# A change to a kernel

A Trainium2 kernel in raw Bass. Each change is traced through the code before it is run; then its result is given, and at the end why.

## The inputs

From the reference program:

~~~python
kernel_name = 'mk_cond_seq_d1_seqx_r4_389f8b'
_drawn_inputs = setup_inputs
def setup_inputs(seed: int=0):
    np.random.seed(seed)
    _w = jnp.asarray
    def _rec_inputs():
        import jax
        import jax.numpy as jnp
        _rk = jax.random.key(seed)
        x = -0.0003929 + 0.9999 * jax.random.normal(jax.random.fold_in(_rk, 1), (32, 256, 256), jnp.float32)
        _lenS = 256 - jax.random.randint(jax.random.fold_in(_rk, 7), (32,), 0, max(1, 256 // 4) + 1, jnp.int32)
        _lenS2 = 256 - jax.random.randint(jax.random.fold_in(_rk, 8), (32,), 0, max(1, 256 // 4) + 1, jnp.int32)
        cond_256 = -0.0209273 + 1.04763 * jax.random.normal(jax.random.fold_in(_rk, 11), (32, 64), jnp.float32)
        return (x, cond_256)
    x, cond_256 = _rec_inputs()
    def _L0_cond_setup():
        import jax, jax.numpy as jnp
        import numpy as np
        EPS = 1e-06
        def act_quant(x):
            scale = 127.0 / jnp.clip(jnp.max(jnp.abs(x), axis=-1, keepdims=True), 1e-05, None)
            return jnp.clip(jnp.round(x * scale), -128.0, 127.0) / scale
        def weight_quant(w):
            scale = 1.0 / jnp.clip(jnp.mean(jnp.abs(w)), 1e-05, None)
            return jnp.clip(jnp.round(w * scale), -1.0, 1.0) / scale
        key = jax.random.key(seed)
        k0, k1, k2, k3, k4 = jax.random.split(key, 5)
        B, S, D, FF, C = (4, 1024, 256, 1024, 64)
        return {'x': jax.random.normal(k0, (B, S, D), jnp.float32), 'cond': jax.random.normal(k1, (B, C), jnp.float32), 'norm_w': jax.random.normal(k2, (D, C), jnp.float32) * 0.02, 'up_w': jax.random.normal(k3, (2 * FF, D), jnp.float32) * 0.02, 'down_w': jax.random.normal(k4, (D, FF), jnp.float32) * 0.02}
    _L0_cond_all = _L0_cond_setup()
    _L0_cond_in = {k: v for k, v in _L0_cond_all.items() if k in ('norm_w', 'up_w', 'down_w')}
    del _L0_cond_all
    return {'x': x, 'cond_256': cond_256, 'L0_cond_norm_w': _L0_cond_in['norm_w'], 'L0_cond_up_w': _L0_cond_in['up_w'], 'L0_cond_down_w': _L0_cond_in['down_w']}
def setup_inputs(seed=0):
    import zlib
    import numpy as np
    out = dict(_drawn_inputs(seed))
    spreads = {}
    factors = {'cond_256': 8.0, 'L0_cond_norm_w': 8.0}
    for name, (base, spread) in spreads.items():
        noise = np.random.default_rng([zlib.crc32(name.encode()), seed]).standard_normal(out[name].shape)
        drawn = base * np.exp(spread * noise) if base else spread * noise
        out[name] = jnp.asarray(drawn.astype(out[name].dtype))
    for name, factor in factors.items():
        out[name] = (out[name] * factor).astype(out[name].dtype)
    return out
~~~

## The kernel

This version passes the check below.

~~~python
from contextlib import ExitStack
import concourse.bass as bass
from concourse import mybir
P = 128
def build(nc, x, x_t, cond_norm, up_w_t, down_w_t, out):
    fp32, fp32r, bf16, i16 = mybir.dt.float32, mybir.dt.float32r, mybir.dt.bfloat16, mybir.dt.int16
    ALU, ACT, AX = mybir.AluOpType, mybir.ActivationFunctionType, mybir.AxisListType
    B, _, _, D = x.shape
    D = x.shape[3]
    TPB = x.shape[2]
    C = cond_norm.shape[0]
    KD = D // P
    NP = up_w_t.shape[0]
    W = up_w_t.shape[4]
    FF = NP * W
    KF = FF // P
    TILES = B * TPB
    UNIT = 4
    UNITS = TILES // UNIT
    RMS_EPS = 1e-6
    CLIP = 1e-5
    ROUND = 1.5 * 2.0 ** 23
    LAG = 3
    ctx = ExitStack()
    with ctx:
        def sb(name, shape, dt):
            return ctx.enter_context(nc.sbuf_tensor(name, shape, dt))
        def ps(name, shape, dt):
            return ctx.enter_context(nc.psum_tensor(name, shape, dt))
        def sem(name):
            return ctx.enter_context(nc.semaphore(name))
        up_raw = sb("up_raw", [P, NP * 2, KD, W], fp32)
        up_hi = sb("up_hi", [P, NP * 2, KD, W], fp32r)
        up_lo = sb("up_lo", [P, NP * 2, KD, W], fp32r)
        down_raw = sb("down_raw", [P, KF, D], fp32)
        down_tmp = sb("down_tmp", [P, KF, D], fp32)
        down_t = sb("down_t", [P, KF, D], bf16)
        cond_norm_sb = sb("cond_norm_sb", [C, B + D], fp32)
        warm = sb("warm", [P, 256], bf16)
        scale_t = sb("scale_t", [P, KD, B], fp32)
        ones = sb("ones", [P, P], fp32)
        ident = sb("ident", [P, P], bf16)
        minus_half = sb("minus_half", [P, 1], fp32)
        rms_eps = sb("rms_eps", [P, 1], fp32)
        abs_sum = sb("abs_sum", [P, 1], fp32)
        mean_abs = sb("mean_abs", [P, 1], fp32)
        down_scale = sb("down_scale", [P, 1], fp32)
        x_all = sb("x_all", [P, B, TPB, D], fp32)
        xt_in = [sb(f"xt_in{i}", [P, KD, TPB, P], fp32) for i in range(2)]
        scaled = [sb(f"scaled{i}", [P, KD, P], fp32) for i in range(2)]
        a_hi = [sb(f"a_hi{i}", [P, KD, P], fp32r) for i in range(2)]
        a_lo = [sb(f"a_lo{i}", [P, KD, P], fp32r) for i in range(2)]
        squares = [sb(f"squares{i}", [P, D], fp32) for i in range(2)]
        mean_sq = sb("mean_sq", [P, UNIT], fp32)
        mean_sq_eps = sb("mean_sq_eps", [P, UNIT], fp32)
        rstd = sb("rstd", [P, UNIT], fp32)
        gelu = [sb(f"gelu{i}", [P, W], fp32) for i in range(NP)]
        h = [sb(f"h{i}", [P, FF], fp32) for i in range(2)]
        h_max = sb("h_max", [P, UNIT], fp32)
        last_max = sb("last_max", [P, 3], fp32)
        q_step = sb("q_step", [P, UNIT], fp32)
        q_scale = sb("q_scale", [P, UNIT], fp32)
        y_scale = sb("y_scale", [P, 2 * UNIT], fp32)
        q_rounded = [sb(f"q_rounded{i}", [P, FF], fp32) for i in range(2)]
        q = [sb(f"q{i}", [P, FF], bf16) for i in range(2)]
        q_t = [sb(f"q_t{i}", [P, KF, P], bf16) for i in range(2 * UNIT)]
        y_sb = [sb(f"y_sb{i}", [P, TPB, D], fp32) for i in range(4)]
        p_gate = [ps(f"p_gate{i}", [P, W], fp32) for i in range(NP)]
        p_val = [ps(f"p_val{i}", [P, W], fp32) for i in range(NP)]
        p_y = [ps(f"p_y{i}", [P, 512], fp32) for i in range(4)]
        TAIL = TILES - UNIT - LAG
        p_tail = [p_y[1], p_y[0], p_y[2], p_y[3], p_gate[0], p_val[0]]
        p_last = [p_gate[1][:, :].bitcast(bf16), p_val[1][:, :].bitcast(bf16)]
        HALF = FF // 2
        LAST_AT = TILES - 2
        COLS = D // 2
        last_bank = [p_y[1], p_y[0]]
        def y_bank(u, j):
            static = isinstance(u, int) and UNIT * u + j >= TAIL
            return p_tail[UNIT * u + j - TAIL] if static else p_y[j % 2]
        up_in = [sem(f"up_in{i}") for i in range(NP * 2 * KD)]
        down_in = sem("down_in")
        cond_norm_in = sem("cond_norm_in")
        warm_ready = sem("warm_ready")
        xt_landed = [sem(f"xt_landed{i}") for i in range(2)]
        x_landed = [sem(f"x_landed{i}") for i in range(2)]
        stored = [sem(f"stored{i}") for i in range(4)]
        consts_ready = sem("consts_ready")
        ident_ready = sem("ident_ready")
        pool_step = sem("pool_step")
        dve_step = sem("dve_step")
        last_step = sem("last_step")
        last_rounded = sem("last_rounded")
        last_q = [sem(f"last_q{i}") for i in range(2)]
        last_qt = [sem(f"last_qt{i}") for i in range(2)]
        last_qt_ready = [sem(f"last_qt_ready{i}") for i in range(2)]
        scale_done = sem("scale_done")
        scale_ready = sem("scale_ready")
        up_hi_ready = sem("up_hi_ready")
        up_lo_ready = sem("up_lo_ready")
        abs_ready = sem("abs_ready")
        total_done = sem("total_done")
        ternary_step = sem("ternary_step")
        down_ready = sem("down_ready")
        y_scale_ready = sem("y_scale_ready")
        first_a_ready = sem("first_a_ready")
        a_ready = sem("a_ready")
        a_hi_ready = sem("a_hi_ready")
        second_a_hi_ready = sem("second_a_hi_ready")
        squares_done = sem("squares_done")
        rstd_ready = sem("rstd_ready")
        gate_done = sem("gate_done")
        val_done = sem("val_done")
        gelu_done = sem("gelu_done")
        h_done = sem("h_done")
        q_rounded_ready = sem("q_rounded_ready")
        q_ready = sem("q_ready")
        qt_landed = [sem(f"qt_landed{i}") for i in range(2 * UNIT)]
        y_done = sem("y_done")
        y_ready = sem("y_ready")
        def slot(u, j):
            return (j + UNIT, 1) if isinstance(u, int) and u == UNITS - 1 else (j, u + 1)
        def y_slot(u, i):
            return i + 2 if isinstance(u, int) and u == UNITS - 1 else i
        def units(eng, body, last=None):
            body(0, True)
            with eng.Fori(1, UNITS) as u:
                body(u, False)
        block = ctx.enter_context(nc.Block())
        @block.sync
        def _(sp):
            def load_xt(u, i):
                sp.dma_start(xt_in[i][:, :, :, :], x_t[bass.ds(2 * u + i, 1)]).then_inc(xt_landed[i], 16)
            def load_x(u, i):
                b = 2 * u + i
                sp.dma_start(x_all[:, bass.ds(b, 1), :, :],
                             x[bass.ds(b, 1)].rearrange("b p j d -> p b j d")).then_inc(x_landed[i], 16)
            def store(u, i):
                b = 2 * u + i
                n = y_slot(u, i)
                sp.wait_ge(y_ready, UNIT * u + TPB * i + TPB)
                sp.dma_start(out[bass.ds(b, 1)].rearrange("b p j d -> p b j d"),
                             y_sb[n][:, :, :].rearrange("p (b j) d -> p b j d", b=1)).then_inc(stored[n], 16)
            tiles = sp.alloc_register("tiles")
            def transpose(u, j):
                count = UNIT * u + j + 1
                if not isinstance(u, int):
                    sp.reg_mov(tiles, count)
                    count = tiles
                sp.wait_ge(q_ready, 1)
                sp.wait_ge(q_ready, count)
                n, _ = slot(u, j)
                sp.dma_start_transpose(q_t[n][:, :, :], q[j % 2][:, :]).then_inc(qt_landed[n], 16)
            def load_up(c):
                for k in range(KD):
                    sp.dma_start(up_raw[:, c, k, :], up_w_t[c // 2, c % 2, :, k, :]).then_inc(up_in[c * KD + k], 16)
            sp.dma_start(cond_norm_sb[:, :], cond_norm).then_inc(cond_norm_in, 16)
            load_xt(0, 0)
            load_up(1)
            load_up(2)
            load_x(0, 0)
            load_up(3)
            sp.dma_start(down_raw[:, :, :], down_w_t).then_inc(down_in, 16)
            load_xt(0, 1)
            load_x(0, 1)
            def unit(u, first, last):
                for j in range(UNIT):
                    i = j // TPB
                    if j >= 1:
                        transpose(u, j - 1)
                    elif not first:
                        transpose(u - 1, UNIT - 1)
                    if j % TPB == 0 and not first and not last:
                        store(u - 1, i)
                    if j % TPB == TPB - 1 and not last:
                        if first and j == 1:
                            sp.wait_ge(first_a_ready, 2)
                        else:
                            sp.wait_ge(a_ready, UNIT * u + j - 1)
                        sp.wait_ge(squares_done, UNIT * u + j)
                        load_xt(u + 1, i)
                        load_x(u + 1, i)
            unit(0, True, False)
            with sp.Fori(1, UNITS - 1) as u:
                unit(u, False, False)
            unit(UNITS - 1, False, True)
            store(UNITS - 2, 0)
            store(UNITS - 2, 1)
            store(UNITS - 1, 0)
            sp.wait_ge(y_ready, TILES - 1)
            sp.dma_start(out[B - 1, :, 0, :], y_sb[3][:, 0, :]).then_inc(stored[3], 16)
            sp.wait_ge(y_ready, TILES + 1)
            sp.dma_start(out[B - 1, :, 1, COLS:D], y_sb[3][:, 1, COLS:D]).then_inc(stored[3], 16)
            for i in range(2):
                sp.wait_ge(stored[i], 16 * UNITS)
            sp.wait_ge(stored[2], 16)
            sp.wait_ge(stored[3], 16 * 3)
        @block.gpsimd
        def _(pool):
            pool.memset(ones[:, :], 1.0).then_inc(consts_ready, 1)
            pool.memset(minus_half[:, :], -0.5).then_inc(pool_step, 1)
            pool.memset(rms_eps[:, :], RMS_EPS).then_inc(pool_step, 1)
            pool.memset(ident[:, :], 0.0).then_inc(pool_step, 1)
            pool.wait_ge(pool_step, 3)
            pool.affine_select(out=ident[:, :], in_=ident[:, :], compare_op=ALU.not_equal, fill=1.0, base=0,
                               pattern=[[-1, P]], channel_multiplier=1).then_inc(ident_ready, 1)
            pool.wait_ge(scale_ready, 1)
            BEFORE, PER_TILE = 3 + 2, 3
            def tile(u, j, first):
                i, half, s = j // TPB, j % TPB, j % 2
                t = UNIT * u + j
                step = BEFORE + PER_TILE * (t - 2)
                b = 2 * u + i
                by_others = first and j < 2
                if half == 0 and not by_others:
                    pool.wait_ge(xt_landed[i], 16 * (u + 1))
                if not by_others:
                    pool.wait_ge(val_done, NP * (t - 1))
                scale = scale_t[:, :, bass.ds(b, 1)].to_broadcast([P, KD, P])
                def mean():
                    pool.wait_ge(squares_done, t + 1)
                    pool.tensor_tensor(mean_sq_eps[:, j:j + 1], mean_sq[:, j:j + 1], rms_eps[:, :],
                                       ALU.add).then_inc(pool_step, 1)
                def product():
                    pool.tensor_tensor(scaled[s][:, :, :], xt_in[i][:, :, half, :], scale,
                                       ALU.mult).then_inc(pool_step, 1)
                    pool.tensor_tensor(a_hi[s][:, :, :], xt_in[i][:, :, half, :], scale,
                                       ALU.mult).then_inc(pool_step, 1)
                def low_part():
                    pool.tensor_tensor(a_lo[s][:, :, :], scaled[s][:, :, :], a_hi[s][:, :, :].bitcast(fp32),
                                       ALU.subtract).then_inc(a_ready, 1)
                if by_others:
                    mean()
                    pool.wait_ge(pool_step, BEFORE - 1 + j)
                else:
                    mean()
                    product()
                    pool.wait_ge(pool_step, step + 3)
                    low_part()
                pool.tensor_tensor(rstd[:, j:j + 1], mean_sq_eps[:, j:j + 1], minus_half[:, :],
                                   ALU.pow).then_inc(rstd_ready, 1)
            def unit(u, first):
                for j in range(UNIT):
                    tile(u, j, first)
            units(pool, unit)
        @block.scalar
        def _(act):
            def square(u, j, first=False):
                if not (first and j < 2):
                    act.wait_ge(squares_done, UNIT * u + j - 1)
                i = j // TPB
                if j % TPB == 0:
                    act.wait_ge(x_landed[i], 16 * (u + 1))
                b = 2 * u + i
                act.activation(squares[j % 2][:, :], x_all[:, bass.ds(b, 1), j % TPB, :].rearrange("p b d -> p (b d)"), ACT.Square,
                               scale=D ** -0.5, accum_out=mean_sq[:, j:j + 1]).then_inc(squares_done, 1)
            def integers(u, j, first):
                t = UNIT * u + j
                act.wait_ge(q_rounded_ready, t + 1)
                if not (first and j < 2):
                    before = (u, j - 2) if j >= 2 else (u - 1, j - 2 + UNIT)
                    n, count = slot(*before)
                    act.wait_ge(qt_landed[n], 16 * count)
                act.activation(q[j % 2][:, :], q_rounded[j % 2][:, :], ACT.Copy, bias=-ROUND).then_inc(q_ready, 1)
            for k in range(KD):
                act.dma_start(up_raw[:, 0, k, :], up_w_t[0, 0, :, k, :]).then_inc(up_in[k], 16)
            act.preload_act_table(ACT.Gelu)
            for c in range(NP * 2):
                for k in range(KD):
                    act.wait_ge(up_in[c * KD + k], 16)
                    act.activation(up_hi[:, c, k, :], up_raw[:, c, k, :], ACT.Copy).then_inc(up_hi_ready, 1)
                if c == 2:
                    square(0, 0, True)
            act.wait_ge(xt_landed[0], 16)
            act.wait_ge(scale_ready, 1)
            for k in range(KD):
                last = act.activation(a_hi[1][:, k, :], xt_in[0][:, k, 1, :], ACT.Copy, scale=scale_t[:, k, 0:1])
            last.then_inc(second_a_hi_ready, 1)
            def unit(u, first, last=False):
                for j in range(UNIT):
                    t = UNIT * u + j
                    act.wait_ge(rstd_ready, t + 1)
                    for c in range(NP):
                        act.wait_ge(gate_done, NP * t + c + 1)
                        if not (first and j == 0):
                            act.wait_ge(h_done, NP * (t - 1) + c + 1)
                        act.activation(gelu[c][:, :], p_gate[c][:, :], ACT.Gelu,
                                       scale=rstd[:, j:j + 1]).then_inc(gelu_done, 1)
                        if c == 0 and j >= 1:
                            integers(u, j - 1, first)
                        elif c == 0 and not first:
                            integers(u - 1, UNIT - 1, False)
                        elif c == 0:
                            square(0, 1, True)
                    if first and j == 0:
                        act.wait_ge(down_in, 16)
                        act.activation(down_tmp[:, :, :], down_raw[:, :, :], ACT.Abs,
                                       accum_out=abs_sum[:, :]).then_inc(abs_ready, 1)
                    if j + 2 < UNIT:
                        square(u, j + 2)
                    elif not last:
                        square(u + 1, j + 2 - UNIT)
            unit(0, True)
            with act.Fori(1, UNITS - 1) as u:
                unit(u, False)
            unit(UNITS - 1, False, last=True)
            act.wait_ge(last_rounded, 1)
            n, count = slot(UNITS - 1, UNIT - 3)
            act.wait_ge(qt_landed[n], 16 * count)
            act.activation(q[1][:, 0:HALF], q_rounded[1][:, 0:HALF], ACT.Copy, bias=-ROUND).then_inc(last_q[0], 1)
            act.wait_ge(last_qt[0], 1)
            act.activation(q_t[-1][:, 0:KF // 2, :], p_last[0][:, 0:HALF].rearrange("p (k t) -> p k t", t=P),
                           ACT.Copy).then_inc(last_qt_ready[0], 1)
            act.wait_ge(y_ready, TILES)
            act.dma_start(out[B - 1, :, 1, 0:COLS], y_sb[3][:, 1, 0:COLS]).then_inc(stored[3], 16)
        @block.vector
        def _(dve):
            nc.vector.memset(warm[:, :], 0.0).then_inc(warm_ready, 1)
            for i in range(2):
                dve.sem_inc(stored[i], 16)
            dve.wait_ge(scale_done, 1)
            nc.vector.tensor_scalar(scale_t[:, :, :], p_y[0][:, 0:KD * B].rearrange("p (k b) -> p k b", k=KD),
                                    1.0, None, ALU.add).then_inc(scale_ready, 1)
            dve.wait_ge(xt_landed[0], 16)
            dve.wait_ge(scale_ready, 1)
            for k in range(KD):
                nc.vector.tensor_scalar(a_hi[0][:, k, :], xt_in[0][:, k, 0, :], scale_t[:, k, 0:1], None,
                                        ALU.mult).then_inc(a_hi_ready, 1)
            def low_part(j):
                for k in range(KD):
                    last = nc.vector.scalar_tensor_tensor(a_lo[j][:, k, :], xt_in[0][:, k, j, :], scale_t[:, k, 0:1],
                                                          a_hi[j][:, k, :].bitcast(fp32),
                                                          op0=ALU.mult, op1=ALU.subtract)
                last.then_inc(first_a_ready, 1)
            dve.wait_ge(a_hi_ready, KD)
            low_part(0)
            for c in range(NP * 2 * KD):
                dve.wait_ge(up_hi_ready, c + 1)
                cols = (slice(None), c // KD, c % KD, slice(None))
                nc.vector.tensor_tensor(up_lo[cols], up_raw[cols], up_hi[cols].bitcast(fp32),
                                        ALU.subtract).then_inc(up_lo_ready, 1)
            dve.wait_ge(second_a_hi_ready, 1)
            low_part(1)
            def ternary(stage):
                if stage == 0:
                    dve.wait_ge(total_done, 1)
                    nc.vector.tensor_scalar(mean_abs[:, :], p_y[1][:, 0:1], 1.0 / (FF * D), CLIP,
                                            ALU.mult, ALU.max).then_inc(ternary_step, 1)
                    dve.wait_ge(ternary_step, 1)
                    nc.vector.reciprocal(down_scale[:, :], mean_abs[:, :]).then_inc(ternary_step, 1)
                    dve.wait_ge(ternary_step, 2)
                    nc.vector.tensor_scalar(down_tmp[:, :, :], down_raw[:, :, :], down_scale[:, 0:1], ROUND,
                                            ALU.mult, ALU.add).then_inc(ternary_step, 1)
                if stage == 1:
                    dve.wait_ge(ternary_step, 3)
                    nc.vector.tensor_scalar(down_tmp[:, :, :], down_tmp[:, :, :], ROUND, 1.0,
                                            ALU.subtract, ALU.min).then_inc(ternary_step, 1)
                if stage == 2:
                    dve.wait_ge(ternary_step, 4)
                    nc.vector.tensor_scalar(down_t[:, :, :], down_tmp[:, :, :], -1.0, None,
                                            ALU.max).then_inc(down_ready, 1)
            PER_TILE = 3
            def finish(u, j):
                i, half = j // TPB, j % TPB
                t = UNIT * u + j
                dve.wait_ge(y_done, t + 1)
                dve.wait_ge(y_scale_ready, t + 1)
                n, m = y_slot(u, i), slot(u, j)[0]
                if half == 0 and n == i:
                    dve.wait_ge(stored[i], 16 * (u + 1))
                nc.vector.scalar_tensor_tensor(y_sb[n][:, half, :], y_bank(u, j)[:, 0:D], y_scale[:, m:m + 1],
                                               x_all[:, bass.ds(2 * u + i, 1), half, :].rearrange("p b d -> p (b d)"),
                                               op0=ALU.mult, op1=ALU.add).then_inc(y_ready, 1)
            def last_quantised(t, s):
                j = t % UNIT
                dve.wait_ge(h_done, NP * (t + 1))
                nc.vector.tensor_reduce(last_max[:, 2:3], h[s][:, HALF:FF], axis=AX.X, op=ALU.max,
                                        apply_absolute_value=True).then_inc(last_step, 1)
                dve.wait_ge(last_step, 3)
                nc.vector.tensor_scalar(q_step[:, j:j + 1], last_max[:, 2:3], last_max[:, 1:2], 1.0 / 127.0,
                                        ALU.max, ALU.mult).then_inc(last_step, 1)
                dve.wait_ge(last_step, 4)
                nc.vector.reciprocal(q_scale[:, j:j + 1], q_step[:, j:j + 1]).then_inc(last_step, 1)
                dve.wait_ge(q_ready, t - 1)
                dve.wait_ge(last_step, 5)
                for half, done in ((0, last_rounded), (1, last_step)):
                    cols = slice(half * HALF, (half + 1) * HALF)
                    nc.vector.tensor_scalar(q_rounded[s][:, cols], h[s][:, cols], q_scale[:, j:j + 1], ROUND,
                                            ALU.mult, ALU.add).then_inc(done, 1)
                m = slot(t // UNIT, j)[0]
                nc.vector.tensor_scalar(y_scale[:, m:m + 1], q_step[:, j:j + 1], mean_abs[:, 0:1], None,
                                        ALU.mult).then_inc(y_scale_ready, 1)
                n, count = slot(t // UNIT, j - 2)
                dve.wait_ge(qt_landed[n], 16 * count)
                dve.wait_ge(last_step, 6)
                nc.vector.tensor_scalar(q[s][:, HALF:FF], q_rounded[s][:, HALF:FF], ROUND, None,
                                        ALU.subtract).then_inc(last_q[1], 1)
            def unit(u, first, last=False):
                for j in range(UNIT):
                    t, s = UNIT * u + j, j % 2
                    step = PER_TILE * t
                    dve.wait_ge(rstd_ready, t + 1)
                    for c in range(NP):
                        dve.wait_ge(val_done, NP * t + c + 1)
                        dve.wait_ge(gelu_done, NP * t + c + 1)
                        nc.vector.scalar_tensor_tensor(h[s][:, c * W:(c + 1) * W], p_val[c][:, :],
                                                       rstd[:, j:j + 1], gelu[c][:, :],
                                                       op0=ALU.mult, op1=ALU.mult).then_inc(h_done, 1)
                        if first and j == 1 and c == 0:
                            ternary(1)
                        if last and j == UNIT - 1 and c == 0:
                            dve.wait_ge(h_done, NP * t + 1)
                            nc.vector.tensor_reduce(last_max[:, 0:1], h[s][:, 0:HALF], axis=AX.X, op=ALU.max,
                                                    apply_absolute_value=True).then_inc(last_step, 1)
                            dve.wait_ge(last_step, 1)
                            nc.vector.tensor_scalar(last_max[:, 1:2], last_max[:, 0:1], CLIP, None,
                                                    ALU.max).then_inc(last_step, 1)
                        if c == 0 and not last:
                            if j >= LAG:
                                finish(u, j - LAG)
                            elif not first:
                                finish(u - 1, j - LAG + UNIT)
                    if last and j == UNIT - 1:
                        last_quantised(t, s)
                        break
                    dve.wait_ge(h_done, NP * (t + 1))
                    nc.vector.tensor_reduce(h_max[:, j:j + 1], h[s][:, :], axis=AX.X, op=ALU.max,
                                            apply_absolute_value=True).then_inc(dve_step, 1)
                    dve.wait_ge(dve_step, step + 1)
                    nc.vector.tensor_scalar(q_step[:, j:j + 1], h_max[:, j:j + 1], CLIP, 1.0 / 127.0,
                                            ALU.max, ALU.mult).then_inc(dve_step, 1)
                    dve.wait_ge(dve_step, step + 2)
                    nc.vector.reciprocal(q_scale[:, j:j + 1], q_step[:, j:j + 1]).then_inc(dve_step, 1)
                    if not (first and j < 2):
                        dve.wait_ge(q_ready, t - 1)
                    dve.wait_ge(dve_step, step + 3)
                    nc.vector.tensor_scalar(q_rounded[s][:, :], h[s][:, :], q_scale[:, j:j + 1], ROUND,
                                            ALU.mult, ALU.add).then_inc(q_rounded_ready, 1)
                    if first and j == 0:
                        ternary(0)
                    if first and j == 1:
                        ternary(2)
                    m = slot(u, j)[0]
                    nc.vector.tensor_scalar(y_scale[:, m:m + 1], q_step[:, j:j + 1], mean_abs[:, 0:1], None,
                                            ALU.mult).then_inc(y_scale_ready, 1)
            unit(0, True)
            with dve.Fori(1, UNITS - 1) as u:
                unit(u, False)
            unit(UNITS - 1, False, last=True)
            for t in range(TAIL, TILES - 1):
                finish(t // UNIT, t % UNIT)
                if t == TAIL + 2:
                    dve.wait_ge(last_qt[1], 1)
                    nc.vector.tensor_copy(q_t[-1][:, KF // 2:KF, :],
                                          p_last[1][:, 0:HALF].rearrange("p (k t) -> p k t", t=P)
                                          ).then_inc(last_qt_ready[1], 1)
            dve.wait_ge(y_scale_ready, TILES)
            for half in range(2):
                dve.wait_ge(y_done, TILES + half)
                cols = slice(half * COLS, (half + 1) * COLS)
                nc.vector.scalar_tensor_tensor(y_sb[3][:, 1, cols], last_bank[half][:, 0:COLS], y_scale[:, 7:8],
                                               x_all[:, B - 1, 1, cols], op0=ALU.mult,
                                               op1=ALU.add).then_inc(y_ready, 1)
        @block.tensor
        def _(pe):
            def keep_busy(times):
                for _ in range(times):
                    nc.tensor.matmul(p_y[2][:, 0:256], warm[:, 0:P], warm[:, :], start=True, stop=True)
            pe.wait_ge(warm_ready, 1)
            keep_busy(7)
            pe.wait_ge(cond_norm_in, 16)
            for k in range(KD):
                last = nc.tensor.matmul(p_y[0][:, k * B:(k + 1) * B], cond_norm_sb[:, B + k * P:B + (k + 1) * P],
                                        cond_norm_sb[:, 0:B], start=True, stop=True)
            last.then_inc(scale_done, 1)
            keep_busy(4)
            def up_first(j, c):
                banks = ((2 * c, p_gate[c], gelu_done), (2 * c + 1, p_val[c], h_done))
                for col, bank, read in banks:
                    if j == 1:
                        pe.wait_ge(read, c + 1)
                    for a in (a_hi, a_lo):
                        for k in range(KD):
                            if j == 0 and a is a_hi:
                                pe.wait_ge(a_hi_ready, k + 1)
                                pe.wait_ge(up_hi_ready, col * KD + k + 1)
                            elif a is a_hi:
                                pe.wait_ge(second_a_hi_ready, 1)
                            else:
                                pe.wait_ge(first_a_ready, j + 1)
                            nc.tensor.matmul(bank[:, :], a[j][:, k, :], up_hi[:, col, k, :],
                                             start=(a is a_hi and k == 0), stop=False)
                for (col, bank, _), done in zip(banks, (gate_done, val_done)):
                    for k in range(KD):
                        if j == 0:
                            pe.wait_ge(up_lo_ready, col * KD + k + 1)
                        last = nc.tensor.matmul(bank[:, :], a_hi[j][:, k, :], up_lo[:, col, k, :],
                                                start=False, stop=(k == KD - 1))
                    last.then_inc(done, 1)
            def up(u, j, c, first):
                if first and j < 2:
                    up_first(j, c)
                    return
                s = j % 2
                t = UNIT * u + j
                if c == 0:
                    pe.wait_ge(a_ready, t - 1)
                for which, bank, done, read in ((0, p_gate[c], gate_done, gelu_done), (1, p_val[c], val_done, h_done)):
                    col = 2 * c + which
                    pe.wait_ge(read, NP * (t - 1) + c + 1)
                    products = [(a_lo[s], up_hi), (a_hi[s], up_lo), (a_hi[s], up_hi)]
                    for n, (a, w) in enumerate(products):
                        for k in range(KD):
                            last = nc.tensor.matmul(bank[:, :], a[:, k, :], w[:, col, k, :],
                                                    start=(n == 0 and k == 0),
                                                    stop=(n == len(products) - 1 and k == KD - 1))
                    last.then_inc(done, 1)
            def down(u, j, first):
                t = UNIT * u + j
                n, count = slot(u, j)
                pe.wait_ge(qt_landed[n], 16 * count)
                bank = y_bank(u, j)
                if bank in p_gate:
                    pe.wait_ge(gelu_done, NP * (TILES - 1) + p_gate.index(bank) + 1)
                elif bank in p_val:
                    pe.wait_ge(h_done, NP * (TILES - 1) + p_val.index(bank) + 1)
                elif bank in p_y[:2] and not (first and j < 2):
                    pe.wait_ge(y_ready, t - 1)
                if first and j == 0:
                    pe.wait_ge(down_ready, 1)
                for k in range(KF):
                    last = nc.tensor.matmul(bank[:, 0:D], q_t[n][:, k, :], down_t[:, k, :],
                                            start=(k == 0), stop=(k == KF - 1))
                last.then_inc(y_done, 1)
            def last_down():
                for half in range(2):
                    pe.wait_ge(y_ready, TAIL + 1 + half)
                    for k in range(KF):
                        if half == 0 and k % (KF // 2) == 0:
                            pe.wait_ge(last_qt_ready[k // (KF // 2)], 1)
                        last = nc.tensor.matmul(last_bank[half][:, 0:COLS], q_t[-1][:, k, :],
                                                down_t[:, k, half * COLS:(half + 1) * COLS],
                                                start=(k == 0), stop=(k == KF - 1))
                    last.then_inc(y_done, 1)
            def unit(u, first, last=False):
                for j in range(UNIT):
                    up(u, j, 0, first)
                    if last:
                        pass
                    elif j >= LAG:
                        down(u, j - LAG, first)
                    elif not first:
                        down(u - 1, j - LAG + UNIT, False)
                    if first and j == 1:
                        pe.wait_ge(consts_ready, 1)
                        pe.wait_ge(abs_ready, 1)
                        nc.tensor.matmul(p_y[1][:, 0:1], ones[:, :], abs_sum[:, :], start=True,
                                         stop=True).then_inc(total_done, 1)
                    up(u, j, 1, first)
            unit(0, True)
            with pe.Fori(1, UNITS - 1) as u:
                unit(u, False)
            unit(UNITS - 1, False, last=True)
            for t in range(TAIL, TILES):
                if t == LAST_AT:
                    pe.wait_ge(ident_ready, 1)
                    for half in range(2):
                        pe.wait_ge(last_q[half], 1)
                        for k in range(KF // 2):
                            col = half * HALF + k * P
                            last = nc.tensor.transpose(p_last[half][:, k * P:(k + 1) * P], q[1][:, col:col + P],
                                                       ident[:, :])
                        last.then_inc(last_qt[half], 1)
                if t < TILES - 1:
                    down(t // UNIT, t % UNIT, False)
            last_down()
def kernel(x, cond_256, L0_cond_norm_w, L0_cond_up_w, L0_cond_down_w):
    import numpy as np
    import concourse.bacc as bacc
    from concourse.bass_utils import run_bass_kernel_spmd
    B, S, D = x.shape
    KD, TPB = D // P, S // P
    FF = L0_cond_down_w.shape[1]
    W = 512
    tokens = np.ascontiguousarray(x).reshape(B, P, TPB, D)
    laid = {
        "x": tokens,
        "x_t": np.ascontiguousarray(tokens.reshape(B, P, TPB, KD, P).transpose(0, 4, 3, 2, 1)),
        "cond_norm": np.ascontiguousarray(np.concatenate([np.asarray(cond_256).T, np.asarray(L0_cond_norm_w).T], axis=1)),
        "up_w_t": np.ascontiguousarray(
            np.asarray(L0_cond_up_w).reshape(2, FF // W, W, KD, P)[::-1].transpose(1, 0, 4, 3, 2)),
        "down_w_t": np.ascontiguousarray(np.asarray(L0_cond_down_w).reshape(D, FF // P, P).transpose(2, 1, 0)),
    }
    nc = bacc.Bacc("TRN2", target_bir_lowering=False, num_devices=1)
    args = [nc.dram_tensor(name, a.shape, mybir.dt.from_np(a.dtype), kind="ExternalInput").ap()
            for name, a in laid.items()]
    out = nc.dram_tensor("out", (B, P, TPB, D), mybir.dt.float32, kind="ExternalOutput").ap()
    build(nc, *args, out)
    r = run_bass_kernel_spmd(nc, [laid], core_ids=[0])
    return r.results[0]["out"].reshape(B, S, D)
~~~

## The check

Each version is built for the chip and then run in the instruction-level simulator with its race detector on. The run must end, and the outputs must be finite and agree with the reference within bounds. A version can fail by a data race, a semaphore race, a deadlock, NaN or inf, wrong values, a read of memory that it has not written, or a refusal by the build. The simulator fills memory that was never written with NaN and refuses most reads of bytes that still belong to an earlier tile.

## Change 1, to the kernel above

~~~diff
--- before.py
+++ after.py
@@ -505,16 +505,25 @@
                 t = UNIT * u + j
                 if c == 0:
                     pe.wait_ge(a_ready, t - 1)
-                for which, bank, done, read in ((0, p_gate[c], gate_done, gelu_done), (1, p_val[c], val_done, h_done)):
-                    col = 2 * c + which
-                    pe.wait_ge(read, NP * (t - 1) + c + 1)
-                    products = [(a_lo[s], up_hi), (a_hi[s], up_lo), (a_hi[s], up_hi)]
-                    for n, (a, w) in enumerate(products):
-                        for k in range(KD):
-                            last = nc.tensor.matmul(bank[:, :], a[:, k, :], w[:, col, k, :],
-                                                    start=(n == 0 and k == 0),
-                                                    stop=(n == len(products) - 1 and k == KD - 1))
-                    last.then_inc(done, 1)
+                gate, val = p_gate[c], p_val[c]
+                ROWS = P // 2
+                products = [(a_lo[s], up_hi), (a_hi[s], up_lo), (a_hi[s], up_hi)]
+                def half(bank, col, rows, n, k, first_rows):
+                    a, w = products[n]
+                    here = slice(rows * ROWS, (rows + 1) * ROWS)
+                    return nc.tensor.matmul(bank[:, :], a[here, k, :], w[here, col, k, :],
+                                            start=(n == 0 and k == 0 and first_rows),
+                                            stop=(n == len(products) - 1 and k == KD - 1 and not first_rows))
+                pe.wait_ge(gelu_done, NP * (t - 1) + c + 1)
+                pe.wait_ge(h_done, NP * (t - 1) + c + 1)
+                for n in range(len(products)):
+                    for k in range(KD):
+                        half(gate, 2 * c, 0, n, k, True)
+                        half(val, 2 * c + 1, 1, n, k, True)
+                        last_gate = half(gate, 2 * c, 1, n, k, False)
+                        last_val = half(val, 2 * c + 1, 0, n, k, False)
+                last_gate.then_inc(gate_done, 1)
+                last_val.then_inc(val_done, 1)
             def down(u, j, first):
                 t = UNIT * u + j
                 n, count = slot(u, j)
~~~

### Trace

1. The diff has one hunk, in the `up` helper of the tensor block.
 - Removed: the loop over `(which, bank, done, read)`, with `pe.wait_ge(read, NP * (t - 1) + c + 1)` taken separately for `p_gate[c]` and `p_val[c]`, and 6 full 128-row matmuls per bank.
 - Added: `ROWS = 64` and a helper `half` that slices partitions `here` of both operands. It sets `start` on `first_rows` and `stop` on `not first_rows`.
 - Added: both waits (`gelu_done`, `h_done`) placed before all matmuls.
 - Added: a loop that issues gate/rows 0, val/rows 1, gate/rows 1, val/rows 0 for each (n, k).
 - Moved: `gate_done` and `val_done` increments go to `last_gate` and `last_val`, after the whole loop.

2. Shapes and operands. `a[here, k, :]` is [64, 128] and `w[here, col, k, :]` is [64, 512], both starting at partition 0 or both at 64. The output is `bank[:, :]`, [128, 512] fp32, which is exactly 2 KiB and so one bank. The operands `a_hi`, `a_lo`, `up_hi` and `up_lo` are all float32r, as before. A start at partition 0 or 64 is a permitted row position, and both operands share it. Nothing on the printed lines makes the operand pair illegal. The Trainium skill does not say whether float32r restricts row tiles, so a refusal stays a small unknown.

3. Are the accumulation flags right? For `p_gate[c]` at n=0, k=0 the first write is rows 0 with `first_rows=True`, so start=True. The next gate write is rows 1 with start=False. For `p_val[c]` the first write is rows 1 with `first_rows=True`, so start=True, then rows 0 with start=False. Each bank gets 3 × 2 × 2 = 12 matmuls, one start and one stop. The stop is on n=2, k=1, `first_rows=False`, the last write of each bank. Gate and val are different banks, so neither start clears the other's bits. If the writes land in sequence, the 64-row halves add up to the former contraction, with only a different fp32 summing order.

4. Do the moved waits make a cycle? Take t=2 (u=0, j=2), c=0: `gelu_done` ≥ 3 and `h_done` ≥ 3. The third gelu is tile 1, c=0, which needs `gate_done` ≥ 3 from `up_first(1, 0)`. The third h needs `val_done` ≥ 3 and that gelu. Both come from instructions already issued. At t=31, c=1 the waits are ≥ 62 and are met by tile 30 alike. ACT's gelu for tile t needs `gate_done` and an older `h_done`, never something after this tile's val. Delaying the gate work until `h_done` costs overlap but closes no loop.

5. Do the counts hold? Each call gives one `gate_done` and one `val_done`. Tiles 0 and 1 go through `up_first`, which is unchanged. At the end there are NP × 32 = 64 of each, so the Pool wait `NP * (t - 1)` and the waits in `down` on `p_gate`/`p_val` are met as before. ACT reads `p_gate[c]` after `last_gate`, while the following `last_val` writes another bank. That does not conflict with ACT, and DVE waits for `val_done`.

6. Who orders the four writes of one step? In the old code every write had the full 128 rows and so used the whole array. Now row tile 0 is array rows 0 to 63 and row tile 1 is rows 64 to 127. For t=2, c=0, n=0, k=0 the queue holds:
 - G0: `p_gate[0]` from row tile 0
 - V1: `p_val[0]` from row tile 1
 - G1: `p_gate[0]` from row tile 1
 - V0: `p_val[0]` from row tile 0

 G0 and G1 write the same 512 columns of one bank on all four quadrants, from different row tiles. V1 and V0 do the same in the val bank.

7. Is queue order sufficient here? The Trainium skill's PSUM page states that different row tiles may not access one PSUM bank at the same time and that software must synchronise them. It also says two TensorE writes from different row tiles of one tiling mode into one bank × quadrant raise the collision error, or give silently wrong sums for small counts. Its tensor engine page says matmuls start and end in program order, yet matmuls in different row groups run concurrently, about 4 ns apart. Start order therefore does not separate G0 from G1.

8. Does the alternation separate them indirectly? G1 shares row tile 1 with V1, which starts just after G0 and streams the same 512 columns. If V1 must stream fully before G1, G0 has drained in practice by then. V0 likewise queues behind G0 in row tile 0, while V1 began only about 4 ns after G0. The separation of V1's tail from V0 is thus a matter of a few nanoseconds plus the start order behind G1. The pattern looks built for this rotation, but it is an argument from equal durations. No semaphore wait stands between G0 and G1, or between V1 and V0.

9. Middle and last trips. From V0 of (n, k) to G0 of the next k both are row tile 0, and the earlier G1 wrote the same gate bank from row tile 1, again unguarded. With 6 steps there are 11 adjacent cross-row-tile pairs at most per bank, and every `up` call from t=2 to t=31 repeats them. The final `last_gate` and `last_val` increments come after the writes, so they order nothing inside the group. `down` keeps full-row matmuls.

10. Are other memories at risk? The reads of `a_lo[s]` and `a_hi[s]` remain behind `a_ready` ≥ t-1. The reads of `up_lo` for every col follow the waits in `up_first(0, c)` on the same engine. Pool overwrites `a_hi[s]` only after `val_done`, which `last_val`, the final matmul, carries. No unwritten bytes are read, so NaN is unlikely.

11. Weighing. Liveness, flags, counts and values close. What stays open is step 7: unguarded writes into one bank from two row tiles, present on every schedule from t=2. A detector that demands an ordering between row tiles would report a PSUM race at G0 against G1. One that accepts the in-order starts and the rotation of step 8 would let the version through. The forecast leans to the race, with a pass as the main alternative and a build refusal over float32r row tiles a smaller one.

Verdict before the run: it fails with a data race (chance of passing: 36 in 100).

### Result

The version failed with a data race.

~~~text
PsumBankConflict: PSUM bank conflict (core 0): PE WRITE(p_gate0) and the earlier PE WRITE(p_gate0) both use PSUM bank 0, partitions 0-31, and nothing orders them: the earlier instruction is PE instruction #63 and engine PE is only synchronized with PE instructions through #50. PSUM collision: two Tensor Engine matmuls from different row tiles (stationary operands at SBUF partitions 0 and 64, tiling mode 64x128) write the same PSUM bank quadrant (partitions 0-127 and 0-127) without ordering. The PE array runs different row tiles of one tiling mode concurrently; on trn2 this is NRT error 1004 (PSUM_COLLISION) at 4 or more fp32 columns per matmul and silently wrong sums at 1-2 columns.
Prior Instruction I-1146 :  PE Matmult wait:S[h_done]>=3 out=[dt.float32@p_gate0_set:[[512, 128], [1, 512]]] in=[dt.float32r@up_hi_set:[[4096, 64], [1, 512]], dt.float32r@a_lo0_set:[[256, 64], [1, 128]]] start_tensor_calc=True stop_tensor_calc=False tile_size=(64, 128) tile_position=(0, 0) 
Current Instruction I-1148 :  PE Matmult out=[dt.float32@p_gate0_set:[[512, 128], [1, 512]]] in=[dt.float32r@up_hi_set+262144:[[4096, 64], [1, 512]], dt.float32r@a_lo0_set+16384:[[256, 64], [1, 128]]] start_tensor_calc=False stop_tensor_calc=False tile_size=(64, 128) tile_position=(64, 0) 
~~~

## Trying a fix

Steps 6 and 7 found it: I-1146 is G0 and I-1148 is G1 at t=2, c=0, from row tiles 0 and 64 into `p_gate0`, with PE synchronized only through #50. A repair must order each bank's change of row tile; one semaphore wait between two phases does so.

~~~diff
--- before.py
+++ after.py
@@ -110,4 +110,5 @@
         squares_done = sem("squares_done")
         rstd_ready = sem("rstd_ready")
+        rows_done = sem("rows_done")
         gate_done = sem("gate_done")
         val_done = sem("val_done")
@@ -519,6 +520,11 @@
                 for n in range(len(products)):
                     for k in range(KD):
-                        half(gate, 2 * c, 0, n, k, True)
-                        half(val, 2 * c + 1, 1, n, k, True)
+                        first_gate = half(gate, 2 * c, 0, n, k, True)
+                        first_val = half(val, 2 * c + 1, 1, n, k, True)
+                first_gate.then_inc(rows_done, 1)
+                first_val.then_inc(rows_done, 1)
+                pe.wait_ge(rows_done, 2 * NP * (t - 2) + 2 * c + 2)
+                for n in range(len(products)):
+                    for k in range(KD):
                         last_gate = half(gate, 2 * c, 1, n, k, False)
                         last_val = half(val, 2 * c + 1, 0, n, k, False)
~~~

Each bank now changes row tile once per call, behind a wait for both first-phase finals. Counts rise by 2 per call, from 2 at t=2 to 120 at t=31, c=1. The next call's first writes follow `gelu_done` and `h_done`. Flags stay one start and one stop. Remaining risks are the detector's view of Pool overwriting `a_hi` behind only `val_done`, and the changed summing order before rounding; both look small. Chance of passing: 86 in 100.

The patched version passed the check.

The run confirms that one wait for both first-phase finals satisfies the detector; the patched version was not run on a chip. The patch cures the fault and keeps gate and value matmuls in opposite row tiles. It gives up the overlap across the phase switch and the order that added the `a_lo` products first. The forecast's "to 120 at t=31, c=1" is not the end of the counts: the last call is t=63, c=1, with 248.

## Why change 1 failed

The rule stands in the Trainium skill's PSUM page: matmuls from different row tiles of one tiling mode may run at the same time, and software must keep them from writing one bank quadrant together. Before the change every write to a gate or value bank used all 128 rows, so queue order was enough. A chip may be harmed too: the skill reports error 1004 measured at 4 or more fp32 columns, and here there are 512.

The trace in hindsight. The first forecast was right that the change fails with a data race. Steps 6 and 7 decided it by naming G0 against G1 and the row-tile rule.

Step 5 is false in "NP × 32 = 64 of each": `TILES = B * TPB` is 32 × 2 = 64, so each semaphore ends at 2 × 64 = 128. Step 9 is false in "from t=2 to t=31": the last tile is t=63. None of this moves the verdict.

Step 8's separation by equal durations was a guess, and the message rejects it for the checker. The runs show that the build accepts float32r row tiles, which settles step 2's doubt as to the build. The value pair was likely a second instance; no message names it, and the patched version's wait covers it too.

To carry over. When a full-height matmul is split by operand partitions into row tiles, check that no two row tiles of one tiling mode write the same PSUM bank quadrant without a wait or an explicit drain between them; interleaving a matmul to another bank gives no order.
